# A change to a kernel

A Trainium2 kernel in raw Bass. Each change is traced through the code before it is run; then its result is given, and at the end why.

## The inputs

From the reference program:

~~~python
kernel_name = 'mk_macaron_d2_jaxref_r4_c2dba2'
~~~

The reference program's inputs, by name, type and shape:

~~~text
L0_attn_x: float32 [2, 2048, 256]
L0_attn_Wq: float32 [256, 256]
L0_attn_Wk: float32 [256, 256]
L0_attn_Wv: float32 [256, 256]
L0_attn_Wo: float32 [256, 256]
L0_attn_Wa: float32 [256, 16]
L0_attn_ba: float32 [16]
L0_attn_Wb: float32 [256, 16]
L0_attn_bb: float32 [16]
L0_attn_Wgd: float32 [256, 128]
L0_attn_Wgu: float32 [128, 256]
L0_attn_rms_w: float32 [16, 16]
L0_attn_qcw: float32 [256, 4]
L0_attn_qcb: float32 [256]
L0_attn_kcw: float32 [256, 4]
L0_attn_kcb: float32 [256]
L0_attn_vcw: float32 [256, 4]
L0_attn_vcb: float32 [256]
L0_ffn_gate_w: float32 [8, 256]
L0_ffn_gate_b: float32 [8]
L0_ffn_expert_w: float32 [8, 256, 256]
L0_ffn_expert_b: float32 [8, 256]
L1_attn_Wq: float32 [256, 256]
L1_attn_bq: float32 [256]
L1_attn_Wk: float32 [256, 256]
L1_attn_bk: float32 [256]
L1_attn_Wv: float32 [256, 256]
L1_attn_bv: float32 [256]
L1_attn_Wo: float32 [256, 256]
L1_attn_bo: float32 [256]
L1_attn_Whel: float32 [16, 64, 16]
L1_attn_bhel: float32 [16, 64]
L1_ffn_prototypes: float32 [32, 256]
L1_ffn_B: float32 [32, 16, 256]
L1_ffn_A: float32 [32, 256, 16]
L1_ffn_bias: float32 [32, 256]
L1_ffn_temp: float32 []
~~~

## The kernel

This version passes the check below. Parts that the changes do not touch are left out, as marked.

~~~python
import math
from contextlib import ExitStack
import concourse.bass as bass
from concourse import mybir
F32 = mybir.dt.float32
F16 = mybir.dt.float16
BF16 = mybir.dt.bfloat16
U32 = mybir.dt.uint32
ALU = mybir.AluOpType
ACT = mybir.ActivationFunctionType
AX = mybir.AxisListType
P = 128
# ... lines 13 to 15 left out
D = 256
CT = D // P
BLK = 512
# ... lines 19 to 23 left out
class Scope:
# ... lines 25 to 33 left out
    def sb(self, name, shape, dtype=F32):
        return self.stack.enter_context(self.nc.sbuf_tensor(f"{self.stage}_{name}", shape, dtype))
    def ps(self, name, shape, dtype=F32):
        return self.stack.enter_context(self.nc.psum_tensor(f"{self.stage}_{name}", shape, dtype))
    def sem(self, name):
        self.semaphores.append(self.nc.alloc_semaphore(f"{self.stage}_{name}"))
        return self.semaphores[-1]
# ... lines 41 to 49 left out
        def _(sp):
            for name in ("mean_matrix", "identity", "head_sum"):
                sp.dma_start(c[name][:], dram[name]).then_inc(loaded, 16)
            for piece in range(X_PIECES):
                at = tokens(piece, N // X_PIECES)
                sp.dma_start(c["x"][:, :, at], dram["x"][:, :, at]).then_inc(c["x_loaded"][piece], 16)
            sp.wait_ge(loaded, 16 * 3)
        @block.vector
        def _(dve):
            nc.vector.memset(c["ln_eps"][:], LN_EPS)
def layer_norm(nc, c, stage, xn, sums, parts=None, x_loaded=None):
    x, mean_matrix = c["x"], c["mean_matrix"]
    SLOTS = 4
    with Scope(nc, stage) as s:
# ... lines 64 to 72 left out
        with nc.Block() as block:
# ... lines 74 to 93 left out
            def _(act):
                nc.scalar.preload_act_table_set(LOG_EXP_SET)
                for n in range(NBLK + 4):
# ... lines 97 to 109 left out
                    if n >= 4 and parts is not None:
                        m = n - 4
                        act.wait_ge(normed, (m + 1) * CT)
                        nc.scalar.activation(parts[:, 0, :, tokens(m)], xn[:, :, tokens(m)], ACT.Copy).then_inc(high_ready, 1)
# ... lines 114 to 137 left out
            def _(pool):
                if parts is not None:
                    for n in range(NBLK):
                        pool.wait_ge(high_ready, n + 1)
                        nc.gpsimd.tensor_tensor(parts[:, 1, 1:, tokens(n)], xn[:, 1:, tokens(n)], parts[:, 0, 1:, tokens(n)], ALU.subtract)
def gated_experts(nc, c, dram, stage, x_loaded=None):
    E = dram["gate_w"].shape[2]
    x = c["x"]
    with Scope(nc, stage) as s:
# ... lines 147 to 175 left out
        with nc.Block() as block:
            @block.sync
            def _(sp):
                for tile, table in ((gate_w, "gate_w"), (gate_b, "gate_b")):
                    sp.dma_start(tile[:], dram[table]).then_inc(tables_loaded, 16)
                with sp.Fori(0, E // 2) as pair:
                    for slot in range(2):
                        sp.wait_ge(pre_ready, (pair * 2 + slot + 1) * PER_EXPERT)
                        sp.wait_ge(hidden_ready, (pair * 2 + slot + 1) * PER_EXPERT)
                        sp.dma_start(expert[:, slot], dram["expert"][:, bass.ds(pair * 2 + slot, 1)].squeeze(1)
                                     ).then_inc(expert_loaded[slot], 16)
            @block.tensor
            def _(pe):
# ... lines 189 to 193 left out
                pe.sem_inc(pre_ready, CREDIT)
# ... lines 195 to 208 left out
            def _(act):
# ... lines 210 to 213 left out
                act.sem_inc(hidden_ready, CREDIT)
                def high_weights(pair, slot):
                    act.wait_ge(expert_loaded[slot], (pair + 1) * 16)
                    act.wait_ge(pre_ready, (pair * 2 + slot + 1) * PER_EXPERT)
                    nc.scalar.activation(weights[:, slot, 0].rearrange("p t d -> p (t d)"), expert[:, slot, 0:CT * D], ACT.Copy).then_inc(high_ready, 1)
# ... lines 219 to 232 left out
            def _(pool):
                with pool.Fori(0, E // 2) as pair:
                    for slot in range(2):
                        pool.wait_ge(high_ready, pair * 2 + slot + 1)
                        nc.gpsimd.tensor_tensor(weights[:, slot, 1].rearrange("p t d -> p (t d)"), expert[:, slot, 0:CT * D],
                                                weights[:, slot, 0].rearrange("p t d -> p (t d)"), ALU.subtract).then_inc(rest_ready, 1)
            @block.vector
            def _(dve):
                dve.wait_ge(tables_loaded, 32)
                nc.vector.tensor_reduce(pooled[:], sums[:].rearrange("p c (b n) -> p c b n", b=B), AX.X, ALU.add).then_inc(gate_step, 1)
# ... lines 243 to 248 left out
                nc.vector.scalar_tensor_tensor(logits[:], logit_sum[:].rearrange("p (b e) -> p b e", b=B), float(D) / T,
                                               over_tiles(gate_b[:], B), ALU.mult, ALU.add).then_inc(gate_step, 1)
# ... lines 251 to 261 left out
                nc.vector.tensor_reduce(total[:], chosen[:], AX.X, ALU.add).then_inc(gate_step, 1)
# ... lines 263 to 268 left out
                dve.sem_inc(added, SLOTS)
                with dve.Fori(0, E // 2) as pair:
                    for u in range(2):
                        for n in range(NBLK):
                            for o in range(CT):
# ... lines 274 to 277 left out
                                nc.vector.scalar_tensor_tensor(x[:, o, tokens(n)], hidden[:, k % SLOTS],
                                                               gate[:, b, bass.ds(pair * 2 + u, 1)], x[:, o, tokens(n)],
                                                               ALU.mult, ALU.add).then_inc(added, 1)
def prototype_mixture(nc, c, dram, stage, result=None):
# ... lines 282 to 287 left out
    with Scope(nc, stage) as s:
# ... lines 289 to 307 left out
        which = s.sb("which", [P, TILES, 8], U32)
# ... lines 309 to 330 left out
        stored = s.sem("stored")
# ... lines 332 to 337 left out
        with nc.Block() as block:
            @block.sync
            def _(sp):
                for tile, table in ((proto, "proto"), (proto_rows, "proto_rows"), (temp, "temp"), (numbers, "numbers"), (down, "proto_B"),
                                    (up, "proto_A"), (bias, "proto_bias"), (spread, "proto_spread")):
                    sp.dma_start(tile[:], dram[table]).then_inc(loaded, 16)
                if result is not None:
                    for n in range(NBLK):
                        sp.wait_ge(added, (n + 2) * CT)
                        sp.dma_start(result[:, :, tokens(n)], x[:, :, tokens(n)]).then_inc(stored, 16)
                    sp.wait_ge(stored, NBLK * 16)
# ... lines 349 to 353 left out
                    mm = nc.tensor.transpose(turned[:, half, at:at + NP], dist[:, tile * P:(tile + 1) * P], c["identity"][0:NP, 0:NP])
# ... lines 355 to 376 left out
                        mm = nc.tensor.transpose(mix_turned[0:NP, n % 2, k * P:(k + 1) * P], picked[:, 0, n * PER_BLK + k], c["identity"][:])
# ... lines 378 to 420 left out
            def _(pool):
                for i, (table, parts) in enumerate(TABLES):
                    pool.wait_ge(tables_high, i + 1)
                    nc.gpsimd.tensor_tensor(parts[:, 1], table[:], parts[:, 0], ALU.subtract).then_inc(tables_rest, 1)
                with pool.Fori(0, NBLK // 2) as pair:
                    for k in range(2 * RT):
                        pool.wait_ge(low_high_ready, pair * 2 * RT + k + 1)
                        nc.gpsimd.tensor_tensor(low_parts[:, 1, k % 4], low[:, k % 2], low_parts[:, 0, k % 4], ALU.subtract).then_inc(low_rest_ready, 1)
            @block.scalar
            def _(act):
# ... lines 431 to 439 left out
                for table, parts in TABLES:
                    nc.scalar.activation(parts[:, 0], table[:], ACT.Copy).then_inc(tables_high, 1)
                nc.scalar.activation(spread_exact[:], spread[:], ACT.Copy).then_inc(tables_high, 1)
                act.wait_ge(route_step, 2 + 2 * TILES)
                nc.scalar.activation(ratio[:], gap[:], ACT.Exp).then_inc(ratio_ready, 1)
                for n in range(NBLK):
                    act.wait_ge(mix_turned_ready, n + 1)
                    nc.scalar.activation(mix_parts[:, 0, tokens(n)], mix_turned[0:NP, n % 2], ACT.Copy).then_inc(mix_high_ready, 1)
                act.sem_inc(wide_ready, AHEAD)
                with act.Fori(0, NBLK // 2) as pair:
                    for k in range(2 * RT):
# ... lines 451 to 453 left out
                        nc.scalar.activation(wide[:, k % 2], wide_sum[:, k % 2], ACT.Copy).then_inc(wide_ready, 1)
                        act.wait_ge(low_ready, count + 1 + AHEAD)
                        act.wait_ge(used, count + 1)
                        nc.scalar.activation(low_parts[:, 0, k % 4], low[:, k % 2], ACT.Copy).then_inc(low_high_ready, 1)
            @block.vector
            def _(dve):
# ... lines 460 to 471 left out
                for n in range(NBLK):
                    dve.wait_ge(d2_ready, n + 1)
                    nc.vector.tensor_scalar(dist[:, tokens(n)], d2[0:NP, n % 2], p2[:, 0:1], 0.0, ALU.add, ALU.max).then_inc(clamped_ready, 1)
# ... lines 475 to 488 left out
                nc.vector.tensor_scalar(share[:, 1], ratio[:], 1.0, None, ALU.add).then_inc(route_step, 1)
# ... lines 490 to 495 left out
                for rank in range(2):
                    nc.vector.tensor_tensor(picked[:, rank], numbers[:].unsqueeze(1).broadcast_to([P, TILES, NP]),
                                            whichf[:, :, rank:rank + 1].broadcast_to([P, TILES, NP]), ALU.is_equal).then_inc(route_step, 1)
                dve.wait_ge(route_step, done + 7)
                for rank in range(2):
                    nc.vector.tensor_tensor(picked[:, rank], picked[:, rank],
                                            share[:, rank].unsqueeze(2).broadcast_to([P, TILES, NP]), ALU.mult).then_inc(route_step, 1)
                dve.wait_ge(route_step, done + 9)
                nc.vector.tensor_tensor(picked[:, 0], picked[:, 0], picked[:, 1], ALU.add).then_inc(picked_ready, 1)
# ... lines 505 to 508 left out
                dve.sem_inc(low_ready, AHEAD)
                dve.sem_inc(used, CREDIT)
                dve.sem_inc(added, CT)
                dve.sem_inc(low_rest_ready, AHEAD)
                with dve.Fori(0, NBLK // 2) as pair:
                    for k in range(2 * RT + 1):
# ... lines 515 to 519 left out
                        if k > 0 and k % RT == 0:
                            n = pair * 2 + k // RT - 1
                            dve.wait_ge(used, (n + 1) * RT + CREDIT)
                            for o in range(CT):
                                nc.vector.tensor_tensor(x[:, o, tokens(n)], x[:, o, tokens(n)], out[:, o], ALU.add).then_inc(added, 1)
HEADS = 16
HD = D // HEADS
# ... lines 527 to 538 left out
def project_qkv(nc, c, dram, stage, xn, qk, v):
    with Scope(nc, stage) as s:
# ... lines 541 to 550 left out
        stored = [s.sem(f"stored{slot}") for slot in range(2)]
# ... lines 552 to 557 left out
        with nc.Block() as block:
            @block.sync
            def _(sp):
                for tile, table in ((w_qk, "att_w_qk"), (w_v, "att_w_v"), (b_qk, "att_b_qk"), (b_v, "att_b_v")):
                    sp.dma_start(tile[:], dram[table]).then_inc(loaded, 16)
                for r in range(len(steps) // HALF):
                    w, tile, n = steps[r * HALF]
                    rows = w * BH * HD + (n // HALF) * D + tile * P
                    sp.wait_ge(rest_ready, (r + 1) * HALF)
                    sp.dma_start(dram["att_dot"][0, rows:rows + P], high[:, r % 2]).then_inc(stored[r % 2], 16)
                    sp.dma_start(dram["att_dot"][1, rows:rows + P], rest[:, r % 2]).then_inc(stored[r % 2], 16)
                for slot in range(2):
                    sp.wait_ge(stored[slot], len(steps) // HALF * 16)
# ... lines 571 to 590 left out
            def _(act):
                for k, (w, tile, n) in enumerate(steps):
                    act.wait_ge(acc_ready, k + 1)
                    nc.scalar.activation(natural(qk[:, tile, w, tokens(n)]), split_tokens(acc[:, k % 4]), ACT.Identity,
                                         bias=b_qk[:, w, tile:tile + 1]).then_inc(qk_ready, 1)
            @block.vector
            def _(dve):
                for k, (w, tile, n) in enumerate(steps):
# ... lines 599 to 601 left out
                    if r >= 2:
                        dve.wait_ge(stored[r % 2], r // 2 * 32)
# ... lines 604 to 608 left out
                for i in range(N // P):
                    k = len(steps) + i
                    dve.wait_ge(acc_ready, k + 1)
                    nc.vector.tensor_tensor(v_sum[:, i % 2], acc[:, k % 4, 0:D], b_v[:], ALU.add).then_inc(v_ready, 1)
# ... lines 613 to 615 left out
                    nc.vector.tensor_scalar(columns[:, :, 0:HD], by_head, V_SCALE, None, ALU.mult).then_inc(v_step, 1)
# ... lines 617 to 620 left out
def helical_features(nc, c, dram, stage, qk):
# ... lines 622 to 625 left out
    STEPS = T // BLK
    ROUNDS = 2 * CT * 2
    HALF = BLK // 2
    blocks = [(group, w, b, n) for group in range(2 * CT) for w in range(2) for b in range(B) for n in range(STEPS)]
    with Scope(nc, stage) as s:
# ... lines 631 to 649 left out
        stored = [s.sem(f"stored{b}") for b in range(B)]
# ... lines 651 to 657 left out
        with nc.Block() as block:
            @block.sync
            def _(sp):
                sp.dma_start(bias[:], dram["att_hel_b"].rearrange("p t h c -> p (t h c)")).then_inc(bias_loaded, 16)
                sp.dma_start(w_hel[:], dram["att_hel_w"]).then_inc(loaded, 16)
                for k, (group, w, b, n) in enumerate(blocks):
                    if n == STEPS - 1:
                        sp.wait_ge(rest_ready, k + 1)
                        rows = slice((w * B + b) * (HEADS * PAIRS) + group * P, (w * B + b) * (HEADS * PAIRS) + (group + 1) * P)
                        for parity in range(2):
                            for part, tile in ((0, high), (1, rest)):
                                sp.dma_start(dram["att_hel"][part, parity, rows].rearrange("r (i u) -> r i u", i=2),
                                             tile[:, b, :, parity]).then_inc(stored[b], 16)
                for b in range(B):
                    sp.wait_ge(stored[b], ROUNDS * 64)
            @block.tensor
            def _(pe):
                pe.wait_ge(bias_loaded, 16)
                for row in PART_ROWS:
                    nc.tensor.matmul(turned[row:row + COMBOS], bias[:], c["identity"][:], start=True, stop=True).then_inc(bias_turned, 1)
# ... lines 678 to 689 left out
            def _(act):
# ... lines 691 to 707 left out
                nc.scalar.activation(*choose(PART_ROWS[1]), ACT.Copy).then_inc(chosen_ready, 1)
# ... lines 709 to 714 left out
            def _(dve):
# ... lines 716 to 738 left out
                def square_sum(k):
# ... lines 740 to 742 left out
                    nc.vector.tensor_tensor(norm_sq[:, k % 2], more_squares[:, k % 2], squares[:, k % 2], ALU.add).then_inc(norm_ready, 1)
# ... lines 744 to 749 left out
                def round_units(k):
                    group, w, b, n = blocks[k]
                    dve.wait_ge(unit_ready, k + 1)
                    if n == 0 and group * 2 + w >= 1:
                        dve.wait_ge(stored[b], (group * 2 + w) * 64)
# ... lines 755 to 763 left out
            def _(pool):
                pool.wait_ge(cleared, 1)
                nc.gpsimd.tensor_copy(*choose(PART_ROWS[2])).then_inc(chosen_ready, 1)
                for k, (group, w, b, n) in enumerate(blocks):
                    pool.wait_ge(high_ready, k + 1)
                    nc.gpsimd.tensor_tensor(rest[:, b, :, :, n * HALF:(n + 1) * HALF], by_parity(unit[:, k % 2]), high[:, b, :, :, n * HALF:(n + 1) * HALF],
                                            ALU.subtract).then_inc(rest_ready, 1)
def head_attention(nc, c, dram, stage, v):
    with Scope(nc, stage) as s:
# ... lines 773 to 795 left out
        STEPS = 2 * QT
# ... lines 797 to 806 left out
        W_CREDIT, H_CREDIT, R_CREDIT, K_CREDIT, O_CREDIT = 2 * STEPS, 4, 4, 2, 2
# ... lines 808 to 815 left out
        with nc.Block() as block:
            @block.sync
            def _(sp):
                hel, dot = dram["att_hel"], dram["att_dot"]
                def load(quad, slot):
                    head = quad * SLOTS + slot
                    at_q, at_k = bass.ds(head * PAIRS, PAIRS), bass.ds(head * PAIRS + BH * PAIRS, PAIRS)
                    for parity in range(2):
                        rows = slice(parity * PAIRS, (parity + 1) * PAIRS)
                        more_rows = slice(HX + parity * PAIRS, HX + (parity + 1) * PAIRS)
                        for tile, rows_of, number, source in (
# ... lines 827 to 829 left out
                            sp.dma_start(tile[rows_of, slot, number], source).then_inc(loaded[slot], 16)
                    for part, (q_part, k_part) in enumerate(((0, 0), (0, 1), (1, 0))):
                        rows = slice(HX + part * HD, HX + (part + 1) * HD)
                        sp.dma_start(q[rows, slot, 0], dot[q_part, bass.ds(head * HD, HD)]).then_inc(loaded[slot], 16)
                        sp.dma_start(k[rows, slot, 0], dot[k_part, bass.ds(head * HD + BH * HD, HD)]).then_inc(loaded[slot], 16)
# ... lines 835 to 838 left out
                def store_out(quad, slot, half):
                    head = quad * SLOTS + slot
                    sp.wait_ge(out_copied, head * 2 + half + 1 + O_CREDIT)
# ... lines 842 to 867 left out
            def _(pool):
                for slot in range(SLOTS):
                    nc.gpsimd.memset(v_head[:, slot, :, V_COLS:], 0.0)
                pool.sem_inc(rest_b_ready, R_CREDIT)
# ... lines 872 to 881 left out
            def _(pe):
# ... lines 883 to 891 left out
                def turn_shifts(quad, slot):
                    pe.wait_ge(max_step, quad * SLOTS + slot + 2)
                    pe.wait_ge(out_copied, (quad * SLOTS + slot) * 2 + 1)
                    nc.tensor.transpose(out[0:QT, 0, 0:P], tile_max[:], c["identity"][:]).then_inc(shift_turned, 1)
# ... lines 896 to 932 left out
                pe.sem_inc(weighed, W_CREDIT)
# ... lines 934 to 944 left out
            def _(act):
# ... lines 946 to 953 left out
                def copy_out(head, half):
                    act.wait_ge(weighed, head * STEPS + (half + 1) * QT + W_CREDIT)
                    act.wait_ge(out_stored[half], head * 96 + 1)
                    nc.scalar.activation(out_copy[:, half], out[:, half], ACT.Copy).then_inc(out_copied, 1)
# ... lines 958 to 963 left out
                act.sem_inc(high_ready, H_CREDIT)
                act.sem_inc(out_copied, O_CREDIT)
# ... lines 966 to 971 left out
            def _(dve):
                def read_peeks(quad, slot, numbers):
                    head = quad * SLOTS + slot
                    for m in numbers:
# ... lines 976 to 978 left out
                        nc.vector.tensor_reduce(maxima[:, m:m + 1], peek[:, m % 2], AX.X, ALU.max).then_inc(peek_read, 1)
                def shifts(quad, slot):
                    head = quad * SLOTS + slot
                    dve.wait_ge(peek_read, (head + 1) * PEEKS + K_CREDIT)
                    nc.vector.tensor_reduce(tile_max[:], maxima[:].rearrange("p (t b) -> p t b", b=4), AX.X, ALU.max).then_inc(max_step, 1)
# ... lines 984 to 1010 left out
                dve.sem_inc(peek_read, K_CREDIT)
                dve.sem_inc(max_step, 1)
                dve.sem_inc(rest_a_ready, R_CREDIT)
                for half in range(2):
                    dve.sem_inc(out_stored[half], 1)
# ... lines 1016 to 1025 left out
def project_out(nc, c, dram, stage):
    x = c["x"]
    ROWS = P // BH
    with Scope(nc, stage) as s:
# ... lines 1030 to 1038 left out
        with nc.Block() as block:
            @block.sync
            def _(sp):
                sp.dma_start(sums[:], dram["att_sum"].rearrange("h (r t) -> (h r) t", r=ROWS)).then_inc(sums_loaded, 16)
                sp.wait_ge(inverted, 1)
                sp.dma_start(dram["att_inv"].rearrange("h (r t) -> (h r) t", r=ROWS), sums[:]).then_inc(inv_stored, 16)
                sp.wait_ge(inv_stored, 16)
                for b in range(B):
                    for tile in range(CT):
                        first = b * HEADS + tile * HEADS // CT
                        sp.dma_start(inv[:, tile, b * T:(b + 1) * T],
                                     dram["att_inv"][first:first + HEADS // CT].unsqueeze(1).broadcast_to([HEADS // CT, HD, T])).then_inc(inv_loaded[b], 16)
            @block.scalar
            def _(act):
                act.dma_start(w_o[:], dram["att_w_o"]).then_inc(tables_loaded, 16)
                act.dma_start(b_o[:], dram["att_b_o"]).then_inc(tables_loaded, 16)
                for b in range(B):
                    for part in range(2):
                        for tile in range(CT):
                            act.dma_start(parts[:, part, tile, b * T:(b + 1) * T], dram["att_o"][part, b * D + tile * P:b * D + (tile + 1) * P]
                                          ).then_inc(loaded[b], 16)
            @block.tensor
            def _(pe):
                pe.wait_ge(tables_loaded, 32)
                for n in range(NBLK):
                    pe.wait_ge(att_ready, n + 1)
                    if n >= 2:
                        pe.wait_ge(added, (n - 1) * CT)
                    for o in range(CT):
                        for tile in range(CT):
                            mm = nc.tensor.matmul(acc[:, n % 2, o], w_o[:, tile, o * P:(o + 1) * P], parts[:, 0, tile, tokens(n)],
                                                  start=tile == 0, stop=tile == CT - 1)
                        mm.then_inc(acc_ready, 1)
            @block.vector
            def _(dve):
                def add(n):
                    for o in range(CT):
                        dve.wait_ge(acc_ready, n * CT + o + 1)
                        nc.vector.scalar_tensor_tensor(x[:, o, tokens(n)], acc[:, n % 2, o], b_o[:, o:o + 1], x[:, o, tokens(n)],
                                                       ALU.add, ALU.add).then_inc(added, 1)
# ... lines 1079 to 1081 left out
                for n in range(NBLK):
# ... lines 1083 to 1085 left out
                    nc.vector.tensor_tensor(parts[:, 0, :, tokens(n)], parts[:, 0, :, tokens(n)], parts[:, 1, :, tokens(n)], ALU.add).then_inc(whole, 1)
# ... lines 1087 to 1113 left out
QUARTERS = 4
JQ = 16 // QUARTERS
SPAN = 64
CHUNK = 8
CHUNKS = SPAN // CHUNK
# ... lines 1119 to 1124 left out
def delta_gates(nc, c, dram, stage, xn):
    with Scope(nc, stage) as s:
# ... lines 1127 to 1137 left out
        down_sum, down_ready, up_sum, gate_ready, stored = s.sem("down_sum"), s.sem("down_ready"), s.sem("up_sum"), s.sem("gate_ready"), s.sem("stored")
        with nc.Block() as block:
            @block.sync
            def _(sp):
                for tile, table in ((w_ab, "delta_w_ab"), (b_ab, "delta_b_ab"), (w_down, "delta_w_down"), (w_up, "delta_w_up")):
                    sp.dma_start(tile[:], dram[table]).then_inc(loaded, 16)
                for n in range(NBLK):
                    sp.wait_ge(gate_ready, (n + 1) * CT)
                    sp.dma_start(dram["delta_gate"][:, :, tokens(n)], gate[:, :, tokens(n)]).then_inc(stored, 16)
                sp.wait_ge(ab_clipped, NBLK)
                for b in range(B):
                    sp.dma_start(dram["delta_ab"][b], ab[:, b * T:(b + 1) * T]).then_inc(stored, 16)
                sp.wait_ge(stored, (B + NBLK) * 16)
# ... lines 1151 to 1189 left out
            def _(dve):
                for n in range(NBLK):
                    dve.wait_ge(ab_ready, n + 1)
                    nc.vector.tensor_scalar(ab[:, tokens(n)], ab[:, tokens(n)], b_ab[:, 1:2], 1.0, ALU.max, ALU.min).then_inc(ab_clipped, 1)
def delta_projections(nc, c, dram, stage, xn, qkv):
    with Scope(nc, stage) as s:
# ... lines 1196 to 1198 left out
        acc = s.ps("acc", [P, 4, BLK])
# ... lines 1200 to 1204 left out
        with nc.Block() as block:
            @block.sync
            def _(sp):
                sp.dma_start(w_in[:], dram["delta_w_in"]).then_inc(loaded, 16)
                sp.dma_start(taps[:], dram["delta_taps"]).then_inc(loaded, 16)
            @block.tensor
            def _(pe):
                pe.wait_ge(loaded, 32)
                for r, (w, tile) in enumerate(rounds):
                    for n in range(NBLK):
                        k = r * NBLK + n
                        if k >= 4:
                            pe.wait_ge(pre_ready, k - 3)
                        for t in range(CT):
                            mm = nc.tensor.matmul(acc[:, k % 4], w_in[:, w, t, tile * P:(tile + 1) * P], xn[:, t, tokens(n)],
                                                  start=t == 0, stop=t == CT - 1)
                        mm.then_inc(acc_ready, 1)
            @block.scalar
            def _(act):
# ... lines 1224 to 1230 left out
                for r in range(len(rounds)):
                    if r >= 2:
                        act.wait_ge(tap_done, (r - 1) * PER_ROUND)
                    for n in range(NBLK):
                        act.wait_ge(acc_ready, r * NBLK + n + 1)
                        at = TAPS - 1 + n % HALF * BLK
                        nc.scalar.activation(pre[:, r % 2, n // HALF, at:at + BLK], acc[:, (r * NBLK + n) % 4], ACT.Copy).then_inc(pre_ready, 1)
                        if n % HALF == HALF - 1:
# ... lines 1239 to 1241 left out
                            nc.scalar.activation(qkv[:, w, tile, b * T:(b + 1) * T], pre[:, r % 2, b, 0:T], ACT.Copy,
# ... lines 1243 to 1247 left out
            def _(dve):
                nc.vector.memset(pre[:, :, :, 0:TAPS - 1], 0.0).then_inc(zeroed, 1)
                for r, (w, tile) in enumerate(rounds):
                    for tap in range(1, TAPS):
                        for b in range(B):
                            part = qkv[:, w, tile, b * T:(b + 1) * T]
                            if tap == 1:
                                dve.wait_ge(first_tap_done, r * B + b + 1)
                            else:
                                dve.wait_ge(tap_done, r * PER_ROUND + (tap - 2) * B + b + 1)
                            nc.vector.scalar_tensor_tensor(part, pre[:, r % 2, b, tap:tap + T], taps[:, w, tile, tap:tap + 1], part,
                                                           ALU.mult, ALU.add).then_inc(tap_done, 1)
def delta_normalise(nc, c, dram, stage, qkv):
    with Scope(nc, stage) as s:
# ... lines 1262 to 1264 left out
        sums = s.ps("sums", [P, 2, BLK])
        squares_ready, sums_ready, log_ready, inv_ready, unit_ready = (
            s.sem("squares_ready"), s.sem("sums_ready"), s.sem("log_ready"), s.sem("inv_ready"), s.sem("unit_ready"))
        negated, stored = s.sem("negated"), s.sem("stored")
        steps = [(w, tile, n) for w in range(2) for tile in range(CT) for n in range(NBLK)]
        with nc.Block() as block:
            @block.sync
            def _(sp):
                def put(name, tiles, tile):
                    for b in range(B):
                        sp.dma_start(dram[name][b, :, tile * P:(tile + 1) * P].rearrange("r p t -> p r t"),
                                     tiles[:, tile, b * T:(b + 1) * T].rearrange("p (r t) -> p r t", t=SPAN)).then_inc(stored, 16)
                for tile in range(CT):
                    sp.wait_ge(negated, tile + 1)
                    put("delta_v", qkv[:, 2], tile)
                for w, name in enumerate(("delta_q", "delta_k")):
                    for tile in range(CT):
                        sp.wait_ge(unit_ready, (w * CT + tile + 1) * NBLK)
                        put(name, qkv[:, w], tile)
                sp.wait_ge(stored, 3 * CT * B * 16)
            @block.tensor
            def _(pe):
                for k, (w, tile, n) in enumerate(steps):
                    pe.wait_ge(squares_ready, k + 1)
                    if k >= 2:
                        pe.wait_ge(log_ready, k - 1)
                    nc.tensor.matmul(sums[:, k % 2], c["head_sum"][:], squares[:, k % 2], start=True, stop=True).then_inc(sums_ready, 1)
# ... lines 1292 to 1309 left out
            def _(dve):
                for tile in range(CT):
                    nc.vector.tensor_scalar(qkv[:, 2, tile], qkv[:, 2, tile], -1.0, None, ALU.mult).then_inc(negated, 1)
                for k, (w, tile, n) in enumerate(steps):
                    dve.wait_ge(inv_ready, k + 1)
                    part = qkv[:, w, tile, tokens(n)]
                    nc.vector.scalar_tensor_tensor(part, inv[:, k % 2], 1e6, part, ALU.min, ALU.mult).then_inc(unit_ready, 1)
def delta_chunks(nc, c, dram, stage, number):
    PARTS = P // BH
    RUNS = T // SPAN // PARTS // 2
    N_CHUNKS = RUNS * CHUNKS
    C = CHUNK
    with Scope(nc, stage) as s:
        kq = s.sb("kq", [P, 2, RUNS, HD, SPAN])
# ... lines 1324 to 1327 left out
        terms = s.sb("terms", [P, 4, CHUNKS, C, HD])
        own_terms = s.sb("own_terms", [P, 2, CHUNKS, C, HD])
        solve_terms = s.sb("solve_terms", [P, N_CHUNKS, C - 1, C - 1])
        record = s.sb("record", [P, 2, CHUNKS, RECORD])
# ... lines 1332 to 1334 left out
        stored = [s.sem(f"stored{slot}") for slot in range(2)]
# ... lines 1336 to 1345 left out
        def multiply_row(engine, out, run, w, t):
            return engine.tensor_tensor(out[:, :, 0:t + w], by_token(0, run)[:, :, 0:t + w],
                                        by_token(w, run)[:, :, t].unsqueeze(2).broadcast_to([P, CHUNKS, t + w, HD]), ALU.mult)
        with nc.Block() as block:
            @block.sync
            def _(sp):
                for b in range(B):
                    for part in range(PARTS):
                        at = slice((b * PARTS + part) * HEADS, (b * PARTS + part + 1) * HEADS)
                        first = (part * 2 + number) * RUNS
                        for w, name in enumerate(("delta_k", "delta_q")):
                            sp.dma_start(kq[at, w].rearrange("p r i t -> p r (i t)"),
                                         dram[name][b, first:first + RUNS].rearrange("r (h i) t -> h r (i t)", i=HD)).then_inc(loaded, 16)
                            sp.dma_start(ab[at, w], dram["delta_ab"][b, w * HEADS:(w + 1) * HEADS, first * SPAN:(first + RUNS) * SPAN]).then_inc(loaded, 16)
                for run in range(RUNS):
# ... lines 1361 to 1363 left out
                    for b in range(B):
                        for part in range(PARTS):
                            at = slice((b * PARTS + part) * HEADS, (b * PARTS + part + 1) * HEADS)
                            sp.dma_start(dram["delta_record"][b, (part * 2 + number) * RUNS + run], record[at, run % 2].rearrange("p m e -> p (m e)")
                                         ).then_inc(stored[run % 2], 16)
                for slot in range(2):
                    sp.wait_ge(stored[slot], RUNS // 2 * B * PARTS * 16)
            @block.gpsimd
            def _(pool):
# ... lines 1373 to 1378 left out
                for run in range(RUNS):
                    at = slice(run * CHUNKS, (run + 1) * CHUNKS)
                    if run >= 2:
                        pool.wait_ge(stored[run % 2], run // 2 * B * PARTS * 16)
                    for w, first, place in ((0, 0, K_IN), (1, 1, Q_IN)):
                        nc.gpsimd.tensor_tensor(record[:, run % 2, :, place:place + C * HD].rearrange("p m (t i) -> p m t i", i=HD), by_token(w, run),
                                                g[:, at, first:first + C, 0].unsqueeze(3).broadcast_to([P, CHUNKS, C, HD]), ALU.mult
                                                ).then_inc(pool_done, 1)
            @block.scalar
            def _(act):
                act.wait_ge(solve_step, SOLVED)
                for run in range(RUNS):
                    at = slice(run * CHUNKS, (run + 1) * CHUNKS)
                    if run >= 2:
                        act.wait_ge(stored[run % 2], run // 2 * B * PARTS * 16)
                    nc.scalar.activation(record[:, run % 2, :, SOLVE:SOLVE + C * C], solve[:, at].rearrange("p n t s -> p n (t s)"), ACT.Copy).then_inc(copied, 1)
                    nc.scalar.activation(record[:, run % 2, :, DECAY], g[:, at, C, 0], ACT.Copy).then_inc(copied, 1)
            @block.vector
            def _(dve):
# ... lines 1398 to 1401 left out
                for t in range(C):
                    dve.wait_ge(g_step, t + 1)
                    nc.vector.tensor_tensor(g[:, :, t + 1, 0:t + 1], g[:, :, t, 0:t + 1], alpha[:, :, t].unsqueeze(2).broadcast_to([P, N_CHUNKS, t + 1]),
                                            ALU.mult).then_inc(g_step, 1)
                dve.wait_ge(zeroed, 2)
                def sum_row(out, run, w, t):
                    return nc.vector.tensor_reduce(gram[:, w, run * CHUNKS:(run + 1) * CHUNKS, t, 0:t + w], out[:, :, 0:t + w], AX.X, ALU.add)
# ... lines 1409 to 1427 left out
                nc.vector.tensor_scalar(solve[:].rearrange("p n t s -> p n (t s)")[:, :, 0:C * C:C + 1], beta, -1.0, None, ALU.mult).then_inc(solve_step, 1)
                dve.wait_ge(solve_step, 2)
                nc.vector.tensor_tensor(low, low, beta[:, :, 1:].unsqueeze(3).broadcast_to([P, N_CHUNKS, C - 1, C - 1]), ALU.mult).then_inc(solve_step, 1)
                for t in range(1, C):
                    dve.wait_ge(solve_step, 3 + 2 * (t - 1))
                    nc.vector.tensor_tensor(solve_terms[:, :, 0:t, 0:t], solve[:, :, 0:t, 0:t].rearrange("p n s c -> p n c s"),
                                            gram[:, 0, :, t, 0:t].unsqueeze(2).broadcast_to([P, N_CHUNKS, t, t]), ALU.mult).then_inc(solve_step, 1)
                    dve.wait_ge(solve_step, 3 + 2 * (t - 1) + 1)
                    nc.vector.tensor_reduce(solve[:, :, t, 0:t], solve_terms[:, :, 0:t, 0:t], AX.X, ALU.add, negate=True).then_inc(solve_step, 1)
                for run in range(RUNS):
                    at = slice(run * CHUNKS, (run + 1) * CHUNKS)
                    if run >= 2:
                        dve.wait_ge(stored[run % 2], run // 2 * B * PARTS * 16)
                    nc.vector.tensor_tensor(record[:, run % 2, :, MIX:MIX + C * C].rearrange("p m (t s) -> p m t s", s=C), gram[:, 1, at],
                                            g[:, at, 1:, 1:], ALU.mult).then_inc(dve_done, 1)
                    nc.vector.tensor_tensor(record[:, run % 2, :, K_OUT:K_OUT + C * HD].rearrange("p m (i s) -> p m i s", s=C),
                                            kq[:, 0, run].rearrange("p i (m u) -> p m i u", u=C),
                                            g[:, at, C, 1:].unsqueeze(2).broadcast_to([P, CHUNKS, HD, C]), ALU.mult).then_inc(dve_done, 1)
def delta_recurrence(nc, c, dram, stage):
    C = CHUNK
    LANES = 2
    JL = JQ // LANES
    with Scope(nc, stage) as s:
        record = s.sb("record", [P, 2, CHUNKS, RECORD])
        vt = s.sb("vt", [P, 2, JQ, SPAN])
        state = s.sb("state", [P, 4, JQ, HD])
        terms = s.sb("terms", [P, 2, CHUNKS, JQ, C, HD + 1])
        error = s.sb("error", [P, 2, JQ, C])
# ... lines 1456 to 1469 stand in the diff
        LOADS = 3 * B * 16 - B * 16
# ... lines 1471 to 1477 stand in the diff
        with nc.Block() as block:
            @block.sync
            def _(sp):
                def load(pair, slot):
                    for b in range(B):
                        half = slice(b * P // B, (b + 1) * P // B)
                        chunk = bass.ds(pair * 2 + slot, 1)
                        sp.dma_start(record[half, slot].rearrange("p m e -> p (m e)"), dram["delta_record"][b, chunk].squeeze(0).unsqueeze(1)
# ... lines 1486 to 1509 stand in the diff
                        for j in range(JQ):
                            ins = nc.scalar.activation(terms[:, slot, :, j, :, HD], vt[:, slot, j].rearrange("p (m t) -> p m t", t=C), ACT.Copy)
                        ins.then_inc(v_ready, 1)
                        for m in range(CHUNKS):
# ... lines 1514 to 1549 stand in the diff
                def link(slot, m, number, at):
                    table = record[:, slot, m]
                    for lane in range(LANES):
                        js = slice(lane * JL, (lane + 1) * JL)
                        dve.wait_ge(chain[lane], number * STEP + C0 + at)
                        if at == 0:
                            ins = product(terms[:, slot, m, js, :, 0:HD], table[:, K_IN:K_IN + C * HD], state[:, (m - 1) % 4, js], C, HD)
                        elif at == 1:
                            ins = nc.vector.tensor_reduce(error[:, m % 2, js], terms[:, slot, m, js], AX.X, ALU.add)
                        elif at == 2:
                            ins = product(u_terms[:, m % 2, js], table[:, SOLVE:SOLVE + C * C], error[:, m % 2, js], C, C)
                        elif at == 3:
                            ins = nc.vector.tensor_reduce(u[:, m % 4, js], u_terms[:, m % 2, js], AX.X, ALU.add)
                        elif at == 4:
                            ins = product(s_terms[:, m % 2, js, :, 0:C], table[:, K_OUT:K_OUT + C * HD], u[:, m % 4, js], HD, C)
                        else:
                            ins = nc.vector.tensor_reduce(state[:, m % 4, js], s_terms[:, m % 2, js], AX.X, ALU.add)
                        ins.then_inc(chain[lane], 1)
                for lane in range(LANES):
# ... lines 1569 to 1589 stand in the diff
        o_all = s.sb("o_all", [P, CT, N])
        gate = s.sb("gate", [P, CT, N])
        w_o = s.sb("w_o", [P, CT, D])
        rms_w = s.sb("rms_w", [P, CT])
        eps = s.sb("eps", [P, 1])
        squares = s.sb("squares", [P, 2, CT, BLK])
        log_sq = s.sb("log_sq", [P, 2, CT, BLK])
        inv = s.sb("inv", [P, 2, CT, BLK])
        sums = s.ps("sums", [P, 2, CT, BLK])
        acc = s.ps("acc", [P, 2, CT, BLK])
        tables_loaded, loaded = s.sem("tables_loaded"), [s.sem(f"loaded{b}") for b in range(B)]
        eps_ready, squares_ready, sums_ready, log_ready, inv_ready, step_done, acc_ready, added = (
            s.sem("eps_ready"), s.sem("squares_ready"), s.sem("sums_ready"), s.sem("log_ready"), s.sem("inv_ready"),
            s.sem("step_done"), s.sem("acc_ready"), s.sem("added"))
        with nc.Block() as block:
            @block.sync
            def _(sp):
                for tile, table in ((w_o, "delta_w_o"), (rms_w, "delta_rms_w")):
                    sp.dma_start(tile[:], dram[table]).then_inc(tables_loaded, 16)
                for b in range(B):
                    for tile in range(CT):
                        sp.dma_start(o_all[:, tile, b * T:(b + 1) * T].rearrange("p (r t) -> p r t", t=SPAN),
                                     dram["delta_o"][b, :, tile * P:(tile + 1) * P].rearrange("r p t -> p r t")).then_inc(loaded[b], 16)
                    sp.dma_start(gate[:, :, b * T:(b + 1) * T], dram["delta_gate"][:, :, b * T:(b + 1) * T]).then_inc(loaded[b], 16)
            @block.tensor
            def _(pe):
                pe.wait_ge(tables_loaded, 32)
                for n in range(NBLK + 1):
# ... lines 1618 to 1654 left out
            def _(dve):
                nc.vector.memset(eps[:], RMS_EPS).then_inc(eps_ready, 1)
                dve.wait_ge(tables_loaded, 32)
                for n in range(NBLK + 1):
# ... lines 1659 to 1668 left out
                    if n >= 1:
                        dve.wait_ge(acc_ready, n)
                        nc.vector.tensor_tensor(x[:, :, tokens(n - 1)], x[:, :, tokens(n - 1)], acc[:, (n - 1) % 2], ALU.add).then_inc(added, 1)
def delta_attention(nc, c, dram, stage):
# ... lines 1673 to 1675 left out
    dram["delta_record"] = nc.dram_tensor("delta_record", (B, T // SPAN, HEADS, CHUNKS * RECORD), F32, kind="Internal").ap()
# ... lines 1677 to 1689 left out
def build(nc, dram):
    with Scope(nc, "main") as s:
        c = {
            "x": s.sb("x", [P, CT, N]),
            "mean_matrix": s.sb("mean_matrix", [P, P]),
            "identity": s.sb("identity", [P, P]),
# ... lines 1696 to 1705 left out
def lay_out(inputs):
# ... lines 1707 to 1709 left out
    def helical_weights(w):
        out = np.zeros((8, HD, CT, 2, 2, QG, PAIRS), np.float32)
        for head in range(HEADS):
            tile, of_eight = divmod(head, 8)
            half, of_four = divmod(of_eight, QG)
            out[of_eight, :, tile, half, :, of_four] = w[head].reshape(PAIRS, 2, HD).transpose(2, 1, 0)
        return out.reshape(P, CT, 2, 2, P)
    arrays = {
        "x": rows(inputs["L0_attn_x"].reshape(N, D).T),
        "mean_matrix": np.full((P, P), 1.0 / D, np.float32),
        "identity": np.eye(P, dtype=np.float32),
# ... lines 1721 to 1767 left out
~~~

## The check

Each version is built for the chip and then run in the instruction-level simulator with its race detector on. The run must end, and the outputs must be finite and agree with the reference within bounds. A version can fail by a data race, a semaphore race, a deadlock, NaN or inf, wrong values, a read of memory that it has not written, or a refusal by the build. The simulator fills memory that was never written with NaN and refuses most reads of bytes that still belong to an earlier tile.

## Change 1, to the kernel above

~~~diff
--- before.py
+++ after.py
@@ -1456,14 +1456,12 @@
         u_terms = s.sb("u_terms", [P, 2, JQ, C, C])
         u = s.sb("u", [P, 4, JQ, C])
         s_terms = s.sb("s_terms", [P, 2, JQ, HD, C + 1])
-        o_terms = s.sb("o_terms", [P, 2, JQ, C, HD + C])
-        FOLD = (HD + C) // 2
-        o_halves = s.sb("o_halves", [P, 2, JQ, C, FOLD])
-        o_quarters = s.sb("o_quarters", [P, 2, JQ, C, FOLD // 2])
+        o_terms = s.sb("o_terms", [P, 2, CHUNKS, JQ, C, HD + C])
+        o_sum = s.ps("o_sum", [P, 2, BLK])
         o_out = s.sb("o_out", [P, 2, JQ, SPAN])
         loaded = [s.sem(f"loaded{slot}") for slot in range(2)]
         stored = [s.sem(f"stored{slot}") for slot in range(2)]
-        o_halves_ready, o_quarters_ready = s.sem("o_halves_ready"), s.sem("o_quarters_ready")
+        o_summed = s.sem("o_summed")
         chain = [s.sem(f"chain{lane}") for lane in range(LANES)]
         v_ready, decayed, o_terms_ready, o_ready = s.sem("v_ready"), s.sem("decayed"), s.sem("o_terms_ready"), s.sem("o_ready")
         ROUNDS = T // SPAN
@@ -1471,7 +1469,7 @@
         STEP = 6
         BEFORE = STEP * CHUNKS * 2
         C0 = BEFORE + 1
-        O_CREDIT = 2 * CHUNKS
+        EVICT_AT = 4
         def wait_chains(queue, count):
             for lane in range(LANES):
                 queue.wait_ge(chain[lane], count)
@@ -1486,24 +1484,31 @@
                                      .broadcast_to([HEADS, QUARTERS, CHUNKS * RECORD])).then_inc(loaded[slot], 16)
                         sp.dma_start(vt[half, slot], dram["delta_v"][b, chunk].rearrange("r (p j) t -> (r p) (j t)", j=JQ)).then_inc(loaded[slot], 16)
                 def store(pair, slot):
-                    sp.wait_ge(o_ready, (pair * 2 + slot + 1) * CHUNKS + O_CREDIT)
+                    sp.wait_ge(o_ready, pair * 2 + slot + 1)
                     for b in range(B):
                         half = slice(b * P // B, (b + 1) * P // B)
                         sp.dma_start(dram["delta_o"][b, bass.ds(pair * 2 + slot, 1)].rearrange("r (p j) t -> (r p) (j t)", j=JQ),
                                      o_out[half, slot]).then_inc(stored[slot], 16)
                 for slot in range(2):
                     load(0, slot)
-                with sp.Fori(1, ROUNDS // 2) as pair:
+                for pair in range(1, ROUNDS // 2):
                     for slot in range(2):
                         store(pair - 1, slot)
                         load(pair, slot)
                 for slot in range(2):
                     store(ROUNDS // 2 - 1, slot)
                 for slot in range(2):
-                    sp.wait_ge(stored[slot], ROUNDS // 2 * 32 + 32)
+                    sp.wait_ge(stored[slot], ROUNDS // 2 * 32)
             @block.scalar
             def _(act):
-                with act.Fori(0, ROUNDS // 2) as pair:
+                def evict(round_number):
+                    slot = round_number % 2
+                    act.wait_ge(o_summed, round_number + 1)
+                    if round_number >= 2:
+                        act.wait_ge(stored[slot], round_number // 2 * 32)
+                    nc.scalar.activation(o_out[:, slot].rearrange("p j (m t) -> p m j t", t=C),
+                                         o_sum[:, slot, 0:CHUNKS * JQ * C].rearrange("p (m j t) -> p m j t", m=CHUNKS, j=JQ), ACT.Copy).then_inc(o_ready, 1)
+                for pair in range(ROUNDS // 2):
                     for slot in range(2):
                         act.wait_ge(loaded[slot], (pair + 1) * LOADS)
                         wait_chains(act, (pair * 2 + slot) * CHUNKS * STEP + 1)
@@ -1514,36 +1519,40 @@
                             wait_chains(act, ((pair * 2 + slot) * CHUNKS + m) * STEP + C0)
                             nc.scalar.activation(s_terms[:, m % 2, :, :, C], state[:, (m - 1) % 4], ACT.Copy,
                                                  scale=record[:, slot, m, DECAY:DECAY + 1]).then_inc(decayed, 1)
+                            if m == EVICT_AT and pair * 2 + slot >= 1:
+                                evict(pair * 2 + slot - 1)
+                evict(ROUNDS - 1)
+            @block.tensor
+            def _(pe):
+                for round_number in range(ROUNDS):
+                    slot = round_number % 2
+                    pe.wait_ge(o_terms_ready, (round_number + 1) * CHUNKS * 2)
+                    if round_number >= 2:
+                        pe.wait_ge(o_ready, round_number - 1)
+                    by_element = o_terms[:, slot].rearrange("p m j t e -> p e (m j t)")
+                    for e in range(HD + C):
+                        mm = nc.tensor.matmul(o_sum[:, slot, 0:CHUNKS * JQ * C], c["identity"][:], by_element[:, e], start=e == 0, stop=e == HD + C - 1)
+                    mm.then_inc(o_summed, 1)
             @block.gpsimd
             def _(pool):
-                with pool.Fori(0, ROUNDS // 2) as pair:
+                for pair in range(ROUNDS // 2):
                     for slot in range(2):
                         pool.wait_ge(loaded[slot], (pair + 1) * LOADS)
+                        if pair >= 1:
+                            pool.wait_ge(o_summed, pair * 2 + slot - 1)
                         for m in range(CHUNKS):
                             number = (pair * 2 + slot) * CHUNKS + m
                             table = record[:, slot, m]
                             wait_chains(pool, number * STEP + C0)
-                            nc.gpsimd.tensor_tensor(o_terms[:, m % 2, :, :, 0:HD], state[:, (m - 1) % 4].unsqueeze(2).broadcast_to([P, JQ, C, HD]),
+                            nc.gpsimd.tensor_tensor(o_terms[:, slot, m, :, :, 0:HD], state[:, (m - 1) % 4].unsqueeze(2).broadcast_to([P, JQ, C, HD]),
                                                     table[:, Q_IN:Q_IN + C * HD].rearrange("p (t i) -> p t i", i=HD).unsqueeze(1)
                                                     .broadcast_to([P, JQ, C, HD]), ALU.mult).then_inc(o_terms_ready, 1)
                             wait_chains(pool, number * STEP + C0 + 4)
-                            nc.gpsimd.tensor_tensor(o_terms[:, m % 2, :, :, HD:], u[:, m % 4].unsqueeze(2).broadcast_to([P, JQ, C, C]),
+                            nc.gpsimd.tensor_tensor(o_terms[:, slot, m, :, :, HD:], u[:, m % 4].unsqueeze(2).broadcast_to([P, JQ, C, C]),
                                                     table[:, MIX:MIX + C * C].rearrange("p (t s) -> p t s", s=C).unsqueeze(1)
                                                     .broadcast_to([P, JQ, C, C]), ALU.mult).then_inc(o_terms_ready, 1)
-                            pool.wait_ge(o_terms_ready, number * 2 + 2)
-                            nc.gpsimd.tensor_tensor(o_halves[:, m % 2], o_terms[:, m % 2, :, :, 0:FOLD], o_terms[:, m % 2, :, :, FOLD:], ALU.add
-                                                    ).then_inc(o_halves_ready, 1)
-                            pool.wait_ge(o_halves_ready, number + 1)
-                            pool.wait_ge(o_ready, number + O_CREDIT - 1)
-                            nc.gpsimd.tensor_tensor(o_quarters[:, m % 2], o_halves[:, m % 2, :, :, 0:FOLD // 2], o_halves[:, m % 2, :, :, FOLD // 2:],
-                                                    ALU.add).then_inc(o_quarters_ready, 1)
             @block.vector
             def _(dve):
-                def outputs(pair, slot, m):
-                    dve.wait_ge(o_quarters_ready, (pair * 2 + slot) * CHUNKS + m + 1)
-                    if m == 0:
-                        dve.wait_ge(stored[slot], pair * 32 + 32)
-                    nc.vector.tensor_reduce(o_out[:, slot, :, m * C:(m + 1) * C], o_quarters[:, m % 2], AX.X, ALU.add).then_inc(o_ready, 1)
                 def product(out, matrix, vector, rows, columns):
                     return nc.vector.tensor_tensor(out, matrix.rearrange("p (r c) -> p r c", c=columns).unsqueeze(1).broadcast_to([P, JL, rows, columns]),
                                                    vector.unsqueeze(2).broadcast_to([P, JL, rows, columns]), ALU.mult)
@@ -1569,21 +1578,17 @@
                     dve.sem_inc(chain[lane], BEFORE)
                     dve.wait_ge(chain[lane], BEFORE)
                     nc.vector.memset(state[:, 3, lane * JL:(lane + 1) * JL], 0.0).then_inc(chain[lane], 1)
-                dve.sem_inc(o_ready, O_CREDIT)
-                for slot in range(2):
-                    dve.sem_inc(stored[slot], 32)
-                with dve.Fori(0, ROUNDS // 2) as pair:
+                for pair in range(ROUNDS // 2):
                     for slot in range(2):
                         dve.wait_ge(v_ready, pair * 2 + slot + 1)
                         for m in range(CHUNKS):
                             number = (pair * 2 + slot) * CHUNKS + m
                             for at in range(STEP):
                                 if at == 5:
-                                    if m >= 1:
-                                        outputs(pair, slot, m - 1)
+                                    if number >= 4:
+                                        dve.wait_ge(o_terms_ready, number * 2 - 6)
                                     dve.wait_ge(decayed, number + 1)
                                 link(slot, m, number, at)
-                        outputs(pair, slot, CHUNKS - 1)
 def delta_output(nc, c, dram, stage):
     x = c["x"]
     with Scope(nc, stage) as s:
~~~

### Trace

1. Hunks in order.
- Allocation: `o_terms` grows to [P, 2, CHUNKS, JQ, C, HD + C]; `o_halves` and `o_quarters` go; PSUM `o_sum` [P, 2, 512] arrives; semaphore `o_summed` replaces two others.
- Constants: `O_CREDIT` goes, `EVICT_AT = 4` arrives.
- Sync: `store` waits for `o_ready` at one per round; Python loop; final `stored` wait loses 32.
- Scalar: `evict` copies `o_sum` to `o_out` and increments `o_ready`.
- Tensor: new queue, 24 identity matmuls per round, increments `o_summed`.
- GpSimd: o_terms products go into `[:, slot, m]`; the two folding adds and their waits go; one `o_summed` wait per round.
- Vector: `outputs` and its `o_quarters_ready` wait go, as do the initial credits; before link 5 stands `dve.wait_ge(o_terms_ready, number * 2 - 6)`.

2. Shapes and space. C = 8, HD = 16, JQ = 4, CHUNKS = 8. New `o_terms` is 2·8·4·8·24·4 = 49152 bytes per partition; old it was 6144, plus 3072 and 1536 for the fold tiles. Growth is 38400 bytes. T, RECORD's value and the tiles held by the enclosing scope are left out, so the total cannot be formed. PSUM `o_sum` takes 4 KiB of 16 KiB.

3. Is the matmul operand legal? In `o_terms[:, slot]`, strides are t 24, j 192, m 768. 8·24 = 192 and 4·192 = 768, so `(m j t)` merges into one step-24 run of 256. The output is 256 fp32 = 1 KiB inside one bank; slot 1 starts 2 KiB on. `start=e == 0` clears that bank's bits once per round, and no other group is open in it. Identity times each plane, accumulated, gives the sum over 24 elements. The arithmetic closes.

4. Can PE write a bank that ScalarE reads? Round 2 uses bank slot 0 after `pe.wait_ge(o_ready, 1)`, which is evict(0). Evict(0) waits `o_summed` 1. In general round r waits r−1, evict(r−2). While evict(r−1) reads, PE works on the other bank. The Trainium skill's PSUM page makes the collision a matter of bank and quadrant; the banks differ. This closes by the `o_ready` wait.

5. `o_terms` reuse. Pool round 2 waits `o_summed` ≥ 1·2+0−1 = 1, round 3 waits 2, so slot r%2 was consumed by round r−2. PE round 0 waits 16 increments, which Pool makes in numbers 0 to 7; round 1 waits 32. Both halves 0:HD and HD: are written before the read. Closed.

6. `o_out` and the stores. evict(2) waits `stored[0]` ≥ 32, two DMAs of store round 0. `store(0, 0)` waits `o_ready` 1. The final wait is ROUNDS//2·32, matching ROUNDS//2 stores per slot. Closed.

7. Is there a cycle? Round 1 uses the initially loaded slot 1. At its m = 4, ScalarE runs evict(0), needing Pool's round 0, which depends on chain values already reached or soon reached. Then `store(0, 0)`, `load(1, 0)`, and round 2 begins. The last evict stands after the loop. No queue waits on its own future work; ScalarE issues decayed m = 4 before the evict. No hang is seen.

8. Record reload. `load(pair, slot)` follows evict of round r, issued after ScalarE's `wait_chains` for m = 4 of round r+1. Vector's reads of round r's table are therefore done, and Pool's are covered by `o_summed`. Closed.

9. Ring `u`, four deep. Vector link 3 of number n writes `u[:, m % 4]`; Pool's second product of number n reads it. Number 4 (m = 4) writes `u[:, 0]`, which Pool's number 0 reads in its second product. What makes Vector wait for that read?
Before the change, link 5 of number 3 ran `outputs(pair, slot, 2)`, which waited `o_quarters_ready` ≥ 3, so Pool was through number 2. That wait has gone. Now, for number 4, links 0 to 4 run before the `at == 5` wait, and for numbers 0 to 3 the guard `if number >= 4` is false. Vector's remaining waits up to there are `v_ready` 1, `chain`, and `decayed` up to 4.
`chain` is incremented only by Vector. `decayed` and `v_ready` come from ScalarE, whose waits in round 0 are `loaded` and the chains; evict is skipped because `pair * 2 + slot >= 1` is false. No path comes from Pool. Pool's read of `u[:, 0]` and Vector's write at number 4 are unordered.

10. The middle trip for `u`. At number n, link 3, the last Pool wait was at link 5 of n−1: value 2n−8, which is Pool through n−5 (each number ends at 2·number+2). The read to protect is n−4, needing 2n−6. Short by a full number. In later rounds evict(r−1) orders Pool's previous round before decayed of m = 5. For m = 4 to 7 the read to protect lies in the same round, so that path does not help.

11. Ring `state`. Number 4, link 5 writes `state[:, 0]` after `o_terms_ready` ≥ 4·2−6 = 2. Those two increments are number 0's products. Pool's number 1 first product reads `state[:, (1 - 1) % 4]` = slot 0 and is the third increment. The wait should need 3 to cover it and asks 2. ScalarE's own read of that state at m = 1 is covered by `decayed` ≥ 5, but Pool's is not. In general the wait is 2n−6 where the reader finishes at 2n−5. A second unordered pair.

12. Could time hide both? Pool has two products per number and Vector twelve instructions, so Pool probably keeps up, and values may well be right in the simulated schedule. Yet the waits alone must give the order; Pool and Vector are separate queues, and the Trainium skill's architecture overview states that engines synchronise only through semaphores. No semaphore edge runs from Pool's reads to these writes.

13. Other accesses. `s_terms` and `error` are used by Vector and ScalarE with the `decayed` and `chain` waits unchanged. `o_ready` has one incrementing engine, ScalarE, and `o_summed` one, PE; no wait is met by competing increments.

14. Weighing. Matmul, banks, evict, stores and reload close. What fails is the write-after-read on `u[:, m % 4]`, first met at number 4 link 3 against Pool's number 0 second product, then `state[:, m % 4]` at link 5, one increment short. Both are missing on every schedule as order, though the accesses may be far apart in time. The forecast is a report by the race detector; the leftover doubt is a detector that only sees actual overlap, and the unformed space total.

Verdict before the run: it fails with a data race (chance of passing: 9 in 100).

### Result

The version failed with a data race.

~~~text
RaceCondition: Single-core race (core 0)
WRITE(delta_scan_state) without proper synchronization with prior op READ(delta_scan_state) which is Pool instruction #102, but this WRITE is only synchronized with Pool instructions through #101.
Prior Instruction I-5654 :  PL TensorTensor wait:S[delta_scan_chain1]>=97 out=[dt.float32@delta_scan_o_terms_set:[[12288, 128], [24, 32], [1, 16]]] in=[dt.float32@delta_scan_state_set+192:[[256, 128], [16, 4], [0, 8], [1, 16]], dt.float32@delta_scan_record_set+384:[[8208, 128], [0, 4], [1, 128]]] op=AluOpType.mult  update:S[delta_scan_o_terms_ready]++1
Current Instruction I-7355 : DVE TensorReduce wait:S[delta_scan_chain0]>=120 out=[dt.float32@delta_scan_state_set+192:[[256, 128], [1, 32]]] in=[dt.float32@delta_scan_s_terms_set+576:[[1152, 128], [9, 32], [1, 9]]] op=AluOpType.add axis=AxisListType.X  update:S[delta_scan_chain0]++1
~~~

## Trying a fix

The Pool read waits for `chain1` 97 = `C0`, so it is number 0's first product: it reads `state[:, 3]` at offset 192. The Vector write waits for `chain0` 120 = 3·6 + 97 + 5: number 3, link 5, same slot. Step 11 has the ring but starts at number 4; the new guard `if number >= 4` skips number 3, and `number * 2 - 6` stays one short of the needed 2n−5 afterwards. The change set this off by removing the `outputs` waits. Steps 9 and 10 name the same slip on `u`: link 3 of n+1 needs Pool's count 2(n+1)−6 = 2n−4. Waiting for 2n−4 from number 3 at link 5 covers this `state` write and the next number's `u` write, so one place serves both.

~~~diff
--- before.py
+++ after.py
@@ -1586,6 +1586,6 @@
                             for at in range(STEP):
                                 if at == 5:
-                                    if number >= 4:
-                                        dve.wait_ge(o_terms_ready, number * 2 - 6)
+                                    if number >= 3:
+                                        dve.wait_ge(o_terms_ready, number * 2 - 4)
                                     dve.wait_ge(decayed, number + 1)
                                 link(slot, m, number, at)
~~~

Number 3 now waits for 2, which is all of Pool's number 0; generally number n waits for all of number n−3. That orders both `state` readers and the next `u` writer. Pool's number n−3 needs chain counts that Vector has already passed, its `loaded` wait is the one that ScalarE passed before that round's `v_ready`, and its `o_summed` wait looks two rounds back, so no cycle appears. No memory is added. The remaining doubt is a fault in evict, PE or reload that the first report hid. Chance of passing: 88 in 100.

The patched version passed the check.

The run confirms that the patched version passes the check; it was not run on a chip. The patch cures both rings with one wait, yet no run tested the `u` part alone. The forecast's "orders both `state` readers" is false: the wait orders Pool's read, and ScalarE's is held by `decayed`. Given up is the overlap of link 5 with number n−3's second product; `state` alone needs only that number's first product to be done.

## Why change 1 failed

The deciding rule is in the Trainium skill's architecture overview: engines synchronise only through semaphores. Before the change, `outputs(pair, slot, m - 1)` stood before link 5. At number 3 it waited for `o_quarters_ready` ≥ 3, so Pool had finished number 2's products.

A late Pool on a chip could read the new state, so the harm is real though timing dependent; no chip run shows it.

The trace in hindsight. The class was right, the first pair was not. Step 11 came closest, with `state` and a wait one short, but it began at number 4, although step 9 had noted that the guard is false for numbers 0 to 3.

Step 14 puts the faults in the wrong order. The `u` pair does first arise at number 4 link 3, but the first missing order of all is on `state`, at number 3 link 5. No wait on Pool stands before that link, so "one increment short" does not describe it.

The `u` fault of steps 9 and 10 stood in the failing version but is not in the message; the patched version has neither that fault nor the one on `state`. Step 12's "Pool probably keeps up" was a guess about timing. Step 13 is loose on `error`: in the printed code only Vector touches it, and of the two tiles named there ScalarE writes only `s_terms`. The result settles that the missing order is reported and that the build accepted the space.

To carry over. When a removed consumer step also carried the wait that freed a ring, recompute the replacement count for each ring it protected. Start at the first overwrite, including the one that replaces the initial value in the last slot.
